# A change to a kernel

A Trainium2 kernel in raw Bass. Each change is traced through the code before it is run; then its result is given, and at the end why.

## The inputs

From the reference program:

~~~python
kernel_name = 'mk_xattn_seq_d4_seqx_r2_4af5ff'
~~~

The reference program's inputs, by name, type and shape:

~~~text
x: float32 [2, 2048, 512]
ctx_2048: float32 [2, 77, 1024]
mask_S_fk1: float32 [2048]
mask_S_fk0: float32 [2048]
L0_xattn_Wq: float32 [512, 1024]
L0_xattn_Wk: float32 [1024, 1024]
L0_xattn_Wv: float32 [1024, 1024]
L0_xattn_Wo: float32 [1024, 512]
L0_xattn_bo: float32 [512]
L0_xattn_token_indices_A: int32 [2]
L0_xattn_token_indices_B: int32 [2]
L1_xattn_wq: float32 [512, 512]
L1_xattn_wk: float32 [1024, 128]
L1_xattn_wv: float32 [1024, 128]
L1_xattn_wo: float32 [512, 512]
L1_xattn_norm_w: float32 [512]
L2_xattn_Wq: float32 [512, 1024]
L2_xattn_Wk: float32 [1024, 1024]
L2_xattn_Wv: float32 [1024, 1024]
L2_xattn_Wo: float32 [1024, 512]
L2_xattn_bo: float32 [512]
L2_xattn_token_indices_A: int32 [2]
L2_xattn_token_indices_B: int32 [2]
L3_xattn_wq: float32 [512, 512]
L3_xattn_wk: float32 [1024, 128]
L3_xattn_wv: float32 [1024, 128]
L3_xattn_wo: float32 [512, 512]
L3_xattn_norm_w: float32 [512]
~~~

## The kernel

This version passes the check below. Parts that the changes do not touch are left out, as marked.

~~~python
from contextlib import ExitStack
import numpy as np
import concourse.bass as bass
from concourse import mybir
ALU = mybir.AluOpType
ACT = mybir.ActivationFunctionType
X = mybir.AxisListType.X
F32 = mybir.dt.float32
F32R = mybir.dt.float32r
I32 = mybir.dt.int32
P = 128
ROUNDS = 2
BATCH, ROWS, C = 2, 2048, 512
TOK, CTX = 77, 1024
HEADS = 16
DENSE_D, GROUP_D, KV_HEADS = 64, 32, 4
INNER = HEADS * DENSE_D
KEYS = HEADS * TOK
TILES = ROWS // P
CT, XT = C // P, CTX // P
# ... lines 21 to 39 left out
GROUP_CHUNKS = [range(g * 4 * TOK // P, ((g + 1) * 4 * TOK - 1) // P + 1) for g in range(KV_HEADS)]
FIRST_SLOT = [sum(len(x) for x in GROUP_CHUNKS[:g]) for g in range(KV_HEADS + 1)]
SLOTS = FIRST_SLOT[KV_HEADS]
def window_start(p):
    return p * 2 * TOK // P * P
WINDOW_AT = [0]
for _p in range(PAIRS):
    WINDOW_AT.append(WINDOW_AT[-1] + (-(-(_p + 1) * 2 * TOK // P)) * P - window_start(_p))
def build(nc, x, ctx_t, mask_a, mask_b, d_wq_t, d_wk, d_wv, d_wo, d_bo, d_idx,
          g_wq, g_wk, g_wv, g_wo, g_norm, ident_c, half_c, quarter_c, member_c, select_c, spread_c, token_c, out):
    ctx = ExitStack()
    with ctx:
        def sem(name):
            return ctx.enter_context(nc.semaphore(name))
# ... lines 54 to 59 left out
        select = sb("select", [TOK, TOK + P], F32R)
        spread = sb("spread", [P, KV_HEADS * P], F32R)
        norm_sb = sb("norm_sb", [P, CT])
        ctx_sb = sb("ctx_sb", [P, XT, BATCH * TOK])
        x_ring = sb("x_ring", [P, TILES, C])
        wst = [sb("wst0", [P, XT, C])]
        with ExitStack() as s:
            wst.append(sb("wst1", [P, XT, C], F32, s))
# ... lines 68 to 70 left out
        sb("wst1_place", [P, XT, C])
        small = sb("small", [P, 88])
        banks = ctx.enter_context(nc.psum_tensor("banks", [P, 8, BANK], F32))
# ... lines 74 to 78 left out
        with ExitStack() as s:
# ... lines 80 to 83 left out
            gk = sb("gk", [P, KV_HEADS, 2, BATCH, 4 * TOK], F32R, s)
            gv = sb("gv", [P, BATCH, SLOTS, 2, P], F32R, s)
        with ExitStack() as s:
            select_raw = sb("select_raw", [TOK, TOK + P], F32, s)
            spread_raw = sb("spread_raw", [P, KV_HEADS * P], F32, s)
# ... lines 89 to 123 left out
        with ExitStack() as s:
            sb("gxt_place", [P, 2 * CT * 2 * P], F32, s)
            k1 = sb("k1", [P, 2, BATCH * TOK], F32R, s)
            v1 = sb("v1", [P, BATCH, 2, P], F32R, s)
# ... lines 128 to 131 left out
        g_sum = [small[:, 16:32], small[:, 0:16]]
        g_rcp_of = [small[:, 32:48], small[:, 56:72]]
        g_row_max = small[:, 72:88]
        ssq = small[:, 48:50]
        rms = small[:, 50:52]
        mean_sq = small[:, 52:54]
        exponent = small[:, 54:56]
        x_mid = nc.dram_tensor("x_mid", [BATCH, TILES, P, C], F32, kind="Internal").ap()
        const_in = sem("const_in")
        passed = sem("passed")
        stage_done = sem("stage_done")
        x_there = sem("x_there")
        x_in = [sem(f"x_in{i}") for i in range(TILES)]
        x_out = [sem(f"x_out{i}") for i in range(TILES)]
        xs_ready = sem("xs_ready")
        x_updated = sem("x_updated")
        w_in = [sem("w_in0"), sem("w_in1")]
        gw_in = sem("gw_in")
        aux_in = sem("aux_in")
        proj_done, proj_read = sem("proj_done"), sem("proj_read")
        kbd_ready, vbd_ready, zero_done = sem("kbd_ready"), sem("vbd_ready"), sem("zero_done")
        kt_raw, kt_hi_made, kt_lo_made = sem("kt_raw"), sem("kt_hi_made"), sem("kt_lo_made")
        vt_raw, vt_hi_made, vt_lo_made = sem("vt_raw"), sem("vt_hi_made"), sem("vt_lo_made")
        bias_link = sem("bias_link")
        d_xt_raw, d_xt_hi, d_xt_lo = sem("d_xt_raw"), sem("d_xt_hi"), sem("d_xt_lo")
        d_scores, d_biased, d_max = sem("d_scores"), sem("d_biased"), sem("d_max")
        d_shifted, d_exp, d_sum, d_rcp = sem("d_shifted"), sem("d_exp"), sem("d_sum"), sem("d_rcp")
        d_probs, d_bo_added = sem("d_probs"), sem("d_bo_added")
        d_pt_raw, d_pt_hi, d_pt_lo = sem("d_pt_raw"), sem("d_pt_hi"), sem("d_pt_lo")
        d_out = sem("d_out")
        consts_raw = sem("consts_raw")
        g_proj, kv_hi, kv_lo = sem("g_proj"), sem("kv_hi"), sem("kv_lo")
        k_spread, k_built = sem("k_spread"), sem("k_built")
        v_spread, v_built = sem("v_spread"), sem("v_built")
        wq_hi, wq_lo, wo_hi, wo_lo = sem("wq_hi"), sem("wq_lo"), sem("wo_hi"), sem("wo_lo")
        exponent_set = sem("exponent_set")
        g_sq, g_var, g_rms, g_xn = sem("g_sq"), sem("g_var"), sem("g_rms"), sem("g_xn")
        g_xt_raw, g_xt_hi, g_xt_lo = sem("g_xt_raw"), sem("g_xt_hi"), sem("g_xt_lo")
        g_q, g_qt_hi, g_qt_lo = sem("g_q"), sem("g_qt_hi"), sem("g_qt_lo")
        g_scores, g_max, g_shifted, g_exp = sem("g_scores"), sem("g_max"), sem("g_shifted"), sem("g_exp")
        g_sum_done, g_rcp, g_probs = sem("g_sum_done"), sem("g_rcp"), sem("g_probs")
# ... lines 173 to 178 stand in the diff
            eng.wait_ge(stage_done, 4 * STAGES * rnd + 4 * (n + 1))
            eng.sem_inc(passed, 1)
        def sweep(eng, first, last, loops, step):
            i = first
            for lo, hi in loops:
                while i < lo:
                    step(i, i)
                    i += 1
                with eng.Fori(0, (hi - lo) // UNROLL) as j:
                    for u in range(UNROLL):
                        step(UNROLL * j + (lo + u), lo + u)
                i = hi
            while i <= last:
                step(i, i)
                i += 1
        def there(i, d, lo=0, n=TILES):
            return not isinstance(i, int) or lo <= i + d < n
        def duo(m, d):
            return there(m, d, 0, ALL_DUOS)
        def product(pe, dst, pairs, first=True, last=True, check=True):
            n = 3 * len(pairs)
            at = 0
            for (a_hi, a_lo), (b_hi, b_lo) in pairs:
                for a, b in ((a_hi, b_hi), (a_hi, b_lo), (a_lo, b_hi)):
                    mm = pe.matmul(dst, a, b, start=first and at == 0, stop=last and at == n - 1,
                                   skip_group_check=not check)
                    at += 1
            return mm
        GROUPS = [(ct, h0, nh) for ct in range(CT) for h0, nh in S_BANKS]
        KT_BANKS = (0, 1, 2, 6)
        VT_BANKS = (3, 4, 5)
        HALF = len(GROUPS) // 2
        def key_table_pe(pe, visit, numbers):
            for n in numbers:
                ct, h0, nh = GROUPS[n]
                if n >= len(KT_BANKS):
                    pe.wait_ge(kt_lo_made, visit * len(GROUPS) + n - len(KT_BANKS) + 1)
                for p in range(h0 // 2, (h0 + nh) // 2):
                    at = (p - h0 // 2) * 2 * TOK
                    mm = pe.matmul(banks[:, KT_BANKS[n % 4], at:at + 2 * TOK], wst[0][:, p, ct * P:(ct + 1) * P],
                                   k_bd[:, p, :], start=True, stop=True)
                mm.then_inc(kt_raw, 1)
        def value_table_pe(pe, visit):
            pe.wait_ge(vbd_ready, visit + 1)
            for c in range(CHUNKS):
                if c >= len(VT_BANKS):
                    pe.wait_ge(vt_lo_made, visit * CHUNKS + c - len(VT_BANKS) + 1)
                for p in pairs_of(c):
                    at = WINDOW_AT[p] + c * P - window_start(p)
# ... lines 228 to 233 stand in the diff
            def turn_x(i, u):
                pe.wait_ge(xs_ready, g0 + i + 1)
                for ct in range(CT):
                    mm = pe.transpose(banks[:, 6, ct * P:(ct + 1) * P], xs[:, u % 2, ct * P:(ct + 1) * P], ident[:, :])
                mm.then_inc(d_xt_raw, 1)
            def step(i, u):
                g = g0 + i
                if there(i, -2):
                    if isinstance(i, int) and i == 2:
                        pe.wait_ge(vt_lo_made, CHUNKS * (visit + 1))
                    pe.wait_ge(d_probs, g - 1)
                    for k, (c0, ncs) in enumerate(T_BANKS):
                        if there(i, -3):
                            pe.wait_ge(d_pt_lo, 3 * g - 8 + k)
                        for c in range(c0, c0 + ncs):
                            mm = pe.transpose(banks[0:rows_of(c), 3 + k, (c - c0) * P:(c - c0 + 1) * P],
                                              probs[:, u % 2, c * P:c * P + rows_of(c)], ident[:, :])
                        mm.then_inc(d_pt_raw, 1)
                if isinstance(i, int) and i == TILES and b < BATCH - 1:
                    pe.wait_ge(kbd_ready, visit + 2)
                    pe.wait_ge(d_biased, 3 * (g0 + TILES))
# ... lines 255 to 260 stand in the diff
                        if there(i, -1):
                            pe.wait_ge(d_biased, 3 * g - 2 + k)
                        cols = slice(h0 * TOK, (h0 + nh) * TOK)
                        product(pe, banks[:, k, 0:nh * TOK],
                                [((xt_hi[:, u % 2, ct, :], xt_lo[:, u % 2, ct, :]), (kt_hi[:, ct, cols], kt_lo[:, ct, cols]))
                                 for ct in range(CT)]).then_inc(d_scores, 1)
                if there(i, 1, 1):
                    turn_x(i + 1, u + 1)
                if there(i, -2):
                    if there(i, -3) or b:
                        pe.wait_ge(x_updated, a0 + i - 2)
                    for c in range(CHUNKS):
                        if c % 4 == 0:
                            pe.wait_ge(d_pt_lo, 3 * g - 5 + c // 4)
                        r = rows_of(c)
                        mm = product(pe, banks[:, 7, :], [((pt_hi[0:r, c, :], pt_lo[0:r, c, :]), (vt_hi[0:r, c, :], vt_lo[0:r, c, :]))],
# ... lines 277 to 328 stand in the diff
                d = d0 + m
                for k, (h0, nh) in enumerate(S_BANKS):
                    if side == 0 and duo(m, -1):
                        pe.wait_ge(g_shifted, 6 * d - 2 + k)
                    if side == 1:
                        pe.wait_ge(g_shifted, 6 * d + 1 + k)
                    for grp in range(h0 // 4, -(-(h0 + nh) // 4)):
                        lo, hi = max(h0, 4 * grp), min(h0 + nh, 4 * grp + 4)
                        cols = slice((lo - 4 * grp) * TOK, (hi - 4 * grp) * TOK)
                        own = slice(side * P, (side + 1) * P)
                        mm = product(pe, banks[:, k, (lo - h0) * TOK:(hi - h0) * TOK],
                                     [((qt_hi[:, u % 2, grp, own], qt_lo[:, u % 2, grp, own]),
                                       (gk[:, grp, 0, u // DUOS, cols], gk[:, grp, 1, u // DUOS, cols]))])
                    mm.then_inc(g_scores, 1)
            def turn_probs(t, side, before):
                pe.wait_ge(g_probs, t + 1)
                for k, (c0, ncs) in enumerate(T_BANKS):
                    if before:
                        pe.wait_ge(g_pt_lo, 3 * t - 2 + k)
                    for c in range(c0, c0 + ncs):
                        mm = pe.transpose(banks[0:rows_of(c), 3 + k, (c - c0) * P:(c - c0 + 1) * P],
                                          g_pr[:, side, c * P:c * P + rows_of(c)], ident[:, :])
                    mm.then_inc(g_pt_raw, 1)
            def step(m, u):
                d = d0 + m
                if duo(m, 0):
                    pe.wait_ge(g_qt_lo, 2 * d + 2)
                    if isinstance(m, int) and m == 0:
                        pe.wait_ge(k_built, KV_HEADS * (rnd + 1))
# ... lines 358 to 370 stand in the diff
                        mm = product(pe, banks[:, 6 + g // 2, g % 2 * 2 * P:(g % 2 + 1) * 2 * P],
                                     [((gq_hi[:, ct, g * P:(g + 1) * P], gq_lo[:, ct, g * P:(g + 1) * P]),
# ... lines 373 to 380 stand in the diff
                    pe.wait_ge(g_pt_lo, 6 * d)
                    for g in range(KV_HEADS):
                        if g % 2 == 0:
                            if duo(m, 1):
                                pe.wait_ge(g_qt_lo, 2 * d + 3 + g // 2)
                            elif duo(m, -2):
                                pe.wait_ge(x_updated, a0 + 2 * m - 3 + g // 2)
                        mm = product(pe, banks[:, 6 + g // 2, g % 2 * 2 * P:(g % 2 + 1) * 2 * P],
                                     [((gv[0:rows_of(c), (u - 1) // DUOS, FIRST_SLOT[g] + n, 0, :],
                                         gv[0:rows_of(c), (u - 1) // DUOS, FIRST_SLOT[g] + n, 1, :]),
                                       (gpt_hi[0:rows_of(c), c, :], gpt_lo[0:rows_of(c), c, :]))
                                      for n, c in enumerate(GROUP_CHUNKS[g])])
                        if g % 2:
                            mm.then_inc(g_o, 1)
                if isinstance(m, int) and m == 0:
                    pe.wait_ge(v_built, BATCH * V_LOADS * (rnd + 1))
                if duo(m, 0):
                    turn_probs(2 * d, 0, duo(m, -1))
                if duo(m, 2):
                    pe.wait_ge(g_xn, d + 3)
                    if duo(m, 0):
                        pe.wait_ge(g_shifted, 6 * d + 5)
                    for side in range(2):
                        for ct in range(CT):
                            mm = pe.transpose(banks[:, side, ct * P:(ct + 1) * P], xn[:, side, ct * P:(ct + 1) * P], ident[:, :])
                        mm.then_inc(g_xt_raw, 1)
                if duo(m, -1):
                    if isinstance(m, int) and m == 1:
                        pe.wait_ge(wo_lo, rnd + 1)
                    pe.wait_ge(g_ot_lo, 2 * d)
                    for side in range(2):
# ... lines 412 to 429 stand in the diff
                             (bo_sb, d_bo[bass.ds(rnd, 1)].rearrange("r p n -> p (r n)"))):
                act.dma_start(dst[:, :], src).then_inc(aux_in, 16)
            for n in range(4):
                for t in range(4 * n, 4 * n + 4):
                    act.wait_ge(proj_done, 16 * rnd + t + 1)
                    act.activation((k_t if t < PAIRS else v_t)[:, t % PAIRS, :], banks[:, t % 8, 0:BATCH * TOK],
                                   ACT.Copy).then_inc(proj_read, 1)
                act.dma_start(wst[n % 2][:, :, :], parts[n + 2]).then_inc(w_in[n % 2], 16)
        def key_table_act(act, visit, numbers):
            for n in numbers:
                ct, h0, nh = GROUPS[n]
                act.wait_ge(kt_raw, visit * len(GROUPS) + n + 1)
                act.activation(kt_hi[:, ct, h0 * TOK:(h0 + nh) * TOK], banks[:, KT_BANKS[n % 4], 0:nh * TOK],
                               ACT.Copy).then_inc(kt_hi_made, 1)
        def dense_act(act, rnd, b):
            visit = rnd * BATCH + b
            g0 = visit * TILES
            def xt_part(i, u):
                act.wait_ge(d_xt_raw, g0 + i + 1)
                if there(i, -2):
                    act.wait_ge(d_scores, 3 * (g0 + i) - 3)
                act.activation(xt_hi[:, u % 2, :, :].rearrange("p t n -> p (t n)"), banks[:, 6, :],
                               ACT.Copy).then_inc(d_xt_hi, 1)
            def step(i, u):
                g = g0 + i
# ... lines 455 to 460 left out
                if isinstance(i, int) and i == TILES and b < BATCH - 1:
                    key_table_act(act, visit + 1, range(HALF))
                if isinstance(i, int) and i == TILES + 1 and b < BATCH - 1:
# ... lines 464 to 472 left out
            for c in range(CHUNKS):
                r = rows_of(c)
                act.wait_ge(vt_raw, visit * CHUNKS + c + 1)
                act.activation(vt_hi[0:r, c, :], banks[0:r, VT_BANKS[c % 3], :], ACT.Copy).then_inc(vt_hi_made, 1)
            sweep(act, 0, TILES + 1, [TILE_LOOP], step)
        def copy_probs(act, k, bank, dst):
            c0, ncs = T_BANKS[k]
            full = ncs if rows_of(c0 + ncs - 1) == P else ncs - 1
            ins = act.activation(dst[:, c0:c0 + full, :], banks[:, bank, 0:full * P].rearrange("p (c n) -> p c n", n=P), ACT.Copy)
            if full < ncs:
                c, r = c0 + full, rows_of(c0 + full)
                ins = act.activation(dst[0:r, c, :], banks[0:r, bank, full * P:ncs * P], ACT.Copy)
            return ins
        def rest_of_probs(dve, k, bank, hi, lo):
            c0, ncs = T_BANKS[k]
            full = ncs if rows_of(c0 + ncs - 1) == P else ncs - 1
            at = slice(c0, c0 + full)
            ins = dve.tensor_tensor(lo[:, at, :], banks[:, bank, 0:full * P].rearrange("p (c n) -> p c n", n=P),
                                    hi[:, at, :].bitcast(F32), ALU.subtract)
            if full < ncs:
                c, r = c0 + full, rows_of(c0 + full)
                ins = dve.tensor_tensor(lo[0:r, c, :], banks[0:r, bank, full * P:ncs * P],
# ... lines 495 to 498 left out
        def ring(m, u, k):
            return slot((2 * m + k) % TILES if isinstance(m, int) else 2 * m + (k - TILES * (u // DUOS)))
        def group_act(act, rnd, x0):
# ... lines 502 to 509 left out
            def step(m, u):
# ... lines 511 to 515 left out
                if duo(m, 1):
                    for half_of in range(2):
                        act.wait_ge(g_q, 2 * d + 3 + half_of)
                        act.activation(qt_hi[:, (u + 1) % 2, 2 * half_of:2 * half_of + 2, :],
                                       banks[:, 6 + half_of, :].rearrange("p (g n) -> p g n", g=2), ACT.Copy).then_inc(g_qt_hi, 1)
                for half_of in range(2):
                    if duo(m, -1):
                        act.wait_ge(g_o, 2 * d - 1 + half_of)
                        act.activation(ot_hi[:, 2 * half_of:2 * half_of + 2, :],
                                       banks[:, 6 + half_of, :].rearrange("p (g n) -> p g n", g=2), ACT.Copy).then_inc(g_ot_hi, 1)
# ... lines 526 to 537 left out
                if duo(m, 2):
                    for side in range(2):
                        act.wait_ge(g_xt_raw, 2 * d + 5 + side)
                        act.activation(duo_columns(gxt_hi[:, :, :], side), banks[:, side, :].rearrange("p (t n) -> p t n", t=CT),
                                       ACT.Copy).then_inc(g_xt_hi, 1)
                if duo(m, 3):
                    act.wait_ge(g_rms, d + 4)
                    act.sem_inc(passed, 1)
                    for side in range(2):
                        ins = act.activation(xn[:, side, :], ring(m, u, 6 + side), ACT.Copy, scale=rms[:, side:side + 1])
                    ins.then_inc(g_xn, 1)
            act.wait_ge(gw_in, 80 * rnd + 80)
            for ct in range(CT):
                act.activation(gq_hi[:, ct, :], wst[1][:, ct, :], ACT.Copy, scale=norm_sb[:, ct:ct + 1]).then_inc(wq_hi, 1)
            step(-3, -3)
            act.wait_ge(g_proj, 3 * rnd + 1)
# ... lines 554 to 560 stand in the diff
        BIAS_LINKS = 20
        def bias_dve(dve, rnd):
            links = 0
            def linked(ins):
                nonlocal links
                links += 1
                ins.then_inc(bias_link, 1)
                dve.wait_ge(bias_link, BIAS_LINKS * rnd + links)
            dve.wait_ge(aux_in, 80 * rnd + 80)
            linked(dve.tensor_copy(idx_f[:, 0:4], idx_i[:, :]))
            linked(dve.tensor_scalar(idx_f[:, 4:8], idx_f[:, 0:4], float(TOK), None, ALU.add))
            for n in range(8):
                linked(dve.tensor_scalar(hot[:, n, :], tok_sb[:, :], idx_f[:, n:n + 1], None, ALU.is_equal))
            for n, m in ((0, 1), (0, 4), (0, 5), (2, 3), (2, 6), (2, 7)):
# ... lines 575 to 577 left out
            def outer(dst, s, n):
                mask = m_sb[:, s, :].unsqueeze(2).broadcast_to([P, TILES, TOK])
                token = hot[:, n, :].unsqueeze(1).broadcast_to([P, TILES, TOK])
# ... lines 581 to 586 left out
        def block_diagonal_k(dve, rnd, b):
            dve.tensor_tensor(k_bd[:, :, :].rearrange("p q (h k) -> p q h k", k=TOK),
                              k_t[:, :, b * TOK:(b + 1) * TOK].unsqueeze(2).broadcast_to([P, PAIRS, 2, TOK]),
                              half[:, :].unsqueeze(1).unsqueeze(3).broadcast_to([P, PAIRS, 2, TOK]),
                              ALU.mult).then_inc(kbd_ready, 1)
        def block_diagonal_v(dve, rnd, b):
            dve.wait_ge(zero_done, rnd * BATCH + b + 1)
            for p in range(PAIRS):
                at = WINDOW_AT[p] + 2 * TOK * p - window_start(p)
                ins = dve.tensor_tensor(v_bd[:, at:at + 2 * TOK].rearrange("p (h k) -> p h k", k=TOK),
                                        v_t[:, p, b * TOK:(b + 1) * TOK].unsqueeze(1).broadcast_to([P, 2, TOK]),
                                        half[:, :].unsqueeze(2).broadcast_to([P, 2, TOK]), ALU.mult)
            ins.then_inc(vbd_ready, 1)
        def key_table_dve(dve, visit, numbers):
            for n in numbers:
                ct, h0, nh = GROUPS[n]
                cols = slice(h0 * TOK, (h0 + nh) * TOK)
                dve.wait_ge(kt_hi_made, visit * len(GROUPS) + n + 1)
                dve.tensor_tensor(kt_lo[:, ct, cols], banks[:, KT_BANKS[n % 4], 0:nh * TOK], kt_hi[:, ct, cols].bitcast(F32),
                                  ALU.subtract).then_inc(kt_lo_made, 1)
        def slot(i):
            return x_ring[:, i, :] if isinstance(i, int) else x_ring[:, bass.ds(i, 1), :].rearrange("p a n -> p (a n)")
        def heads3(ap, nh):
            return ap.rearrange("p (h k) -> p h k", h=nh)
        def dense_dve(dve, rnd, b):
            visit = rnd * BATCH + b
            g0, a0 = visit * TILES, (rnd * 2 * BATCH + b) * TILES
            def xt_rest(i, u):
                dve.wait_ge(d_xt_hi, g0 + i + 1)
                dve.tensor_tensor(xt_lo[:, u % 2, :, :].rearrange("p t n -> p (t n)"), banks[:, 6, :],
                                  xt_hi[:, u % 2, :, :].rearrange("p t n -> p (t n)").bitcast(F32), ALU.subtract).then_inc(d_xt_lo, 1)
            def step(i, u):
                g = g0 + i
# ... lines 620 to 628 left out
                if isinstance(i, int) and i == TILES and b < BATCH - 1:
                    key_table_dve(dve, visit + 1, range(HALF))
                if isinstance(i, int) and i == TILES + 1 and b < BATCH - 1:
                    block_diagonal_v(dve, rnd, b + 1)
                    key_table_dve(dve, visit + 1, range(HALF, len(GROUPS)))
                if there(i, 0):
                    bias = bias8[:, i, :] if isinstance(i, int) else bias8[:, bass.ds(i, 1), :].rearrange("p a n -> p (a n)")
                    for k, (h0, nh) in enumerate(S_BANKS):
                        dve.wait_ge(d_scores, 3 * g + k + 1)
                        dve.tensor_tensor(heads3(pr[:, h0 * TOK:(h0 + nh) * TOK], nh), heads3(banks[:, k, 0:nh * TOK], nh),
                                          bias.unsqueeze(1).broadcast_to([P, nh, TOK]), ALU.add).then_inc(d_biased, 1)
                if there(i, 1, 1):
                    xt_rest(i + 1, u + 1)
                if there(i, 0):
                    wide = heads3(pr, HEADS)
                    dve.wait_ge(d_biased, 3 * g + 3)
                    dve.tensor_reduce(row_max, wide, X, ALU.max).then_inc(d_max, 1)
                    dve.wait_ge(d_max, g + 1)
                    dve.tensor_tensor(wide, wide, row_max.unsqueeze(2).broadcast_to([P, HEADS, TOK]),
# ... lines 648 to 653 left out
                    dve.tensor_tensor(wide, wide, row_rcp.unsqueeze(2).broadcast_to([P, HEADS, TOK]),
                                      ALU.mult).then_inc(d_probs, 1)
                if isinstance(i, int) and i == TILES - 2 and b < BATCH - 1:
                    block_diagonal_k(dve, rnd, b + 1)
            if b == 0:
                dve.wait_ge(proj_read, 16 * rnd + PAIRS)
                block_diagonal_k(dve, rnd, b)
                dve.wait_ge(proj_read, 16 * rnd + 2 * PAIRS)
                block_diagonal_v(dve, rnd, b)
                key_table_dve(dve, visit, range(len(GROUPS)))
            xt_rest(0, 0)
            for c in range(CHUNKS):
                r = rows_of(c)
                dve.wait_ge(vt_hi_made, visit * CHUNKS + c + 1)
                dve.tensor_tensor(vt_lo[0:r, c, :], banks[0:r, VT_BANKS[c % 3], :], vt_hi[0:r, c, :].bitcast(F32),
                                  ALU.subtract).then_inc(vt_lo_made, 1)
# ... lines 670 to 678 stand in the diff
                        rows = banks[0:r, bank, c % 2 * 2 * P:(c % 2 + 1) * 2 * P].rearrange("p (a n) -> p a n", a=2)
                        for g in range(KV_HEADS):
                            if c not in GROUP_CHUNKS[g]:
                                continue
                            s0 = FIRST_SLOT[g] + c - GROUP_CHUNKS[g][0]
                            ins = dve.tensor_tensor(gv[0:r, b, s0, :, :].rearrange("p a (r n) -> p a r n", r=4),
                                                    rows[:, :, g * GROUP_D:(g + 1) * GROUP_D].unsqueeze(2).broadcast_to([r, 2, 4, GROUP_D]),
                                                    member[0:r, s0, :].unsqueeze(1).unsqueeze(3).broadcast_to([r, 2, 4, GROUP_D]),
                                                    ALU.mult)
                    ins.then_inc(v_built, 1)
            def shift(t, side):
                for k, (h0, nh) in enumerate(S_BANKS):
                    scores = heads3(banks[:, k, 0:nh * TOK], nh)
                    top = g_row_max[:, h0:h0 + nh]
# ... lines 693 to 695 left out
                    dve.tensor_tensor(heads3(g_pr[:, side, h0 * TOK:(h0 + nh) * TOK], nh), scores,
                                      top.unsqueeze(2).broadcast_to([P, nh, TOK]), ALU.subtract).then_inc(g_shifted, 1)
# ... lines 698 to 702 left out
            def probs_rest(t, side):
                for k in range(len(T_BANKS)):
                    dve.wait_ge(g_pt_hi, 3 * t + k + 1)
                    rest_of_probs(dve, k, 3 + k, duo_columns(gpt_hi[:, :, :], side), duo_columns(gpt_lo[:, :, :], side)).then_inc(g_pt_lo, 1)
            def two_groups(ap, n):
                return ap.rearrange("p (g n) -> p g n", g=n)
            def q_rest(d, u, half_of):
                dve.wait_ge(g_qt_hi, 2 * d + 3 + half_of)
                own = slice(2 * half_of, 2 * half_of + 2)
                dve.tensor_tensor(qt_lo[:, (u + 1) % 2, own, :], two_groups(banks[:, 6 + half_of, :], 2),
                                  qt_hi[:, (u + 1) % 2, own, :].bitcast(F32), ALU.subtract).then_inc(g_qt_lo, 1)
            def step(m, u):
                d = d0 + m
                if duo(m, 0):
# ... lines 717 to 730 stand in the diff
                    for half_of in range(2):
                        own = slice(2 * half_of, 2 * half_of + 2)
                        dve.wait_ge(g_ot_hi, 2 * d - 1 + half_of)
                        dve.tensor_tensor(ot_lo[:, own, :], two_groups(banks[:, 6 + half_of, :], 2),
                                          ot_hi[:, own, :].bitcast(F32), ALU.subtract).then_inc(g_ot_lo, 1)
                if duo(m, 0):
                    denominators(2 * d + 1, 1)
                    probs_rest(2 * d, 0)
                if duo(m, 2):
                    for side in range(2):
                        dve.wait_ge(g_xt_hi, 2 * d + 5 + side)
                        dve.tensor_tensor(duo_columns(gxt_lo[:, :, :], side), two_groups(banks[:, side, :], CT),
                                          duo_columns(gxt_hi[:, :, :], side).bitcast(F32), ALU.subtract).then_inc(g_xt_lo, 1)
                if duo(m, -1):
                    for side in range(2):
                        dve.wait_ge(g_out, 2 * d - 1 + side)
                        own = ring(m, u, side - 2)
                        dve.tensor_tensor(own, banks[:, 6 + side, :], own, ALU.add).then_inc(x_updated, 1)
            for ct in range(CT):
                dve.wait_ge(wq_hi, CT * rnd + ct + 1)
                dve.scalar_tensor_tensor(gq_lo[:, ct, :], wst[1][:, ct, :], norm_sb[:, ct:ct + 1], gq_hi[:, ct, :].bitcast(F32),
                                         ALU.mult, ALU.subtract).then_inc(wq_lo, 1)
            dve.wait_ge(kv_hi, 3 * rnd + 1)
# ... lines 754 to 771 stand in the diff
            def normalise(t, side):
                pool.wait_ge(g_rcp, t + 1)
                wide = heads3(g_pr[:, side, :], HEADS)
                pool.tensor_tensor(wide, wide, g_rcp_of[side].unsqueeze(2).broadcast_to([P, HEADS, TOK]),
                                   ALU.mult).then_inc(g_probs, 1)
            def step(m, u):
                d = d0 + m
                if duo(m, 0):
                    normalise(2 * d, 0)
                    normalise(2 * d + 1, 1)
                if duo(m, 3):
                    pool.wait_ge(g_sq, 2 * d + 8)
                    if duo(m, 2):
                        pool.wait_ge(g_xn, d + 3)
                    pool.sem_inc(passed, 1)
                    pool.tensor_scalar(mean_sq, ssq, 1.0 / C, EPS, ALU.mult, ALU.add).then_inc(g_var, 1)
                    pool.wait_ge(g_var, d + 4)
                    pool.tensor_tensor(rms, mean_sq, exponent, ALU.pow).then_inc(g_rms, 1)
            for m in range(-3, 0):
                step(m, m)
            pool.wait_ge(wo_hi, rnd + 1)
            pool.sem_inc(passed, 1)
            pool.tensor_tensor(go_lo[:, :, :], wst[0][:, 4:8, :], go_hi[:, :, :].bitcast(F32), ALU.subtract).then_inc(wo_lo, 1)
            sweep(pool, 0, ALL_DUOS - 1, DUO_LOOPS, step)
        block = ctx.enter_context(nc.Block())
        @block.tensor
        def _(pe):
# ... lines 799 to 807 stand in the diff
                            mm = pe.matmul(banks[:, t % 8, 0:BATCH * TOK], wst[n % 2][:, kt, m * P:(m + 1) * P],
                                           ctx_sb[:, kt, :], start=kt == 0, stop=kt == XT - 1)
                        mm.then_inc(proj_done, 1)
                for b in range(BATCH):
                    dense_pe(pe, rnd, b)
                stage_end(pe, rnd, 0)
                group_pe(pe, rnd, (rnd * 2 * BATCH + BATCH) * TILES)
                stage_end(pe, rnd, 1)
        @block.scalar
        def _(act):
            act.wait_ge(consts_raw, 16 * 2)
            act.activation(select[:, :], select_raw[:, :], ACT.Copy)
            act.activation(spread[:, :], spread_raw[:, :], ACT.Copy)
            with act.Fori(0, ROUNDS) as rnd:
# ... lines 822 to 838 left out
        def _(pool):
            pool.memset(exponent, -0.5).then_inc(exponent_set, 1)
            pool.wait_ge(exponent_set, 1)
            with pool.Fori(0, ROUNDS) as rnd:
                for b in range(BATCH):
# ... lines 844 to 847 left out
                    for i in range(TILES):
# ... lines 849 to 858 left out
                        if i == 3 and b == BATCH - 1:
                            pool.wait_ge(vt_raw, BATCH * CHUNKS * (rnd + 1))
                            pool.sem_inc(passed, 1)
                            for dst, src in ((kv_weights(0), of_round(g_wk, rnd)), (kv_weights(1), of_round(g_wv, rnd)),
                                             (wst[0][:, 4:8, :], of_round(g_wo, rnd)), (wst[1][:, 0:4, :], of_round(g_wq, rnd)),
                                             (norm_sb[:, :], g_norm[bass.ds(rnd, 1)].rearrange("r p n -> p (r n)"))):
                                pool.dma_start(dst, src).then_inc(gw_in, 16)
                stage_end(pool, rnd, 0)
                group_pool(pool, rnd)
                stage_end(pool, rnd, 1)
        @block.sync
        def _(sp):
            sp.dma_start(ctx_sb[:, :, :], ctx_t.rearrange("(t p) n -> p t n", p=P)).then_inc(const_in, 16)
            for dst, src in ((ident[:, :], ident_c), (half[:, :], half_c), (quarter[:, :], quarter_c), (member[:, :, :], member_c)):
                sp.dma_start(dst, src).then_inc(const_in, 16)
            sp.dma_start(select_raw[:, :], select_c).then_inc(consts_raw, 16)
# ... lines 875 to 881 stand in the diff
                sp.wait_ge(x_in[i], 16 * s + 16)
                sp.sem_inc(x_there, 1)
            for i in range(TILES - AHEAD):
                announce(i, 0)
            def stage(s, dst, src, src_ready=None):
                def load(i):
                    sp.wait_ge(x_out[i], 16 * s + 16)
                    sp.dma_start(x_ring[:, i, :], src[i]).then_inc(x_in[i], 16)
                for i in range(TILES):
                    sp.wait_ge(x_updated, TILES * s + i + 1)
                    sp.dma_start(dst[i], x_ring[:, i, :]).then_inc(x_out[i], 16)
                    if src is not None and i >= 1:
                        load(i - 1)
                    if i < AHEAD:
                        announce(i + TILES - AHEAD, s)
                    elif src is not None:
# ... lines 898 to 902 left out
            with sp.Fori(1, ROUNDS * 2 - 1) as t:
# ... lines 904 to 907 left out
            for i in range(TILES):
                sp.wait_ge(x_out[i], 16 * ROUNDS * 4)
def constants():
# ... lines 911 to 915 left out
    return {
# ... lines 917 to 921 left out
        "spread_c": np.concatenate([(rows[:, None] == g * GROUP_D + rows[None, :] % GROUP_D).astype(np.float32)
                                    for g in range(KV_HEADS)], axis=1),
        "token_c": np.ascontiguousarray(np.broadcast_to(np.arange(TOK, dtype=np.float32), (P, TOK))),
    }
def kernel(**inputs):
# ... lines 927 to 935 left out
    arrays = {
# ... lines 937 to 947 left out
        "g_wk": both_g("wk"),
        "g_wv": both_g("wv"),
# ... lines 950 to 960 left out
~~~

## The check

Each version is built for the chip and then run in the instruction-level simulator with its race detector on. The run must end, and the outputs must be finite and agree with the reference within bounds. A version can fail by a data race, a semaphore race, a deadlock, NaN or inf, wrong values, a read of memory that it has not written, or a refusal by the build. The simulator fills memory that was never written with NaN and refuses most reads of bytes that still belong to an earlier tile. The race detector takes semaphore waits and drains, with what follows from them, as order. Queue order serves between TensorE's matmuls and transposes, except in the row-tile case below; on another engine it does not order a compute instruction's write after an earlier compute instruction's read, whatever the distance. It also counts as data races, when nothing orders them, two engines on one PSUM bank and 32-partition quadrant, reads included; two matmuls from different row tiles of one tiling mode into one bank and quadrant; and two Pool instructions in which different Q7 cores both read or both write the same 16 partitions, the cores being counted from each operand's start partition. A wait on an engine's compute instruction covers its earlier compute instructions. Most reads of SBUF or PSUM bytes last written under another tensor's name are refused, padding included.

## Change 1, to the kernel above

~~~diff
--- before.py
+++ after.py
@@ -173,6 +173,7 @@
         g_pt_raw, g_pt_hi, g_pt_lo = sem("g_pt_raw"), sem("g_pt_hi"), sem("g_pt_lo")
         g_o, g_ot_hi, g_ot_lo = sem("g_o"), sem("g_ot_hi"), sem("g_ot_lo")
         g_out = sem("g_out")
+        W_LOADS = (64, 48)
         STAGES = 2
         def stage_end(eng, rnd, n):
             eng.drain().then_inc(stage_done, 1)
@@ -228,6 +229,17 @@
                     mm = pe.matmul(banks[0:rows_of(c), VT_BANKS[c % 3], :], v_bd[:, at:at + rows_of(c)], wst[1][:, p, :],
                                    start=p == pairs_of(c)[0], stop=p == pairs_of(c)[-1])
                 mm.then_inc(vt_raw, 1)
+        def group_project_k(pe, rnd):
+            pe.wait_ge(gw_in, 80 * rnd + 80)
+            for kt in range(XT):
+                mm = pe.matmul(banks[:, 2, 0:BATCH * TOK], kv_weights(0)[:, kt, :], ctx_sb[:, kt, :], start=kt == 0, stop=kt == XT - 1)
+            mm.then_inc(g_proj, 1)
+        def group_project_v(pe):
+            for b in range(BATCH):
+                for kt in range(XT):
+                    mm = pe.matmul(banks[0:TOK, b, 0:P], ctx_sb[:, kt, b * TOK:(b + 1) * TOK], kv_weights(1)[:, kt, :],
+                                   start=kt == 0, stop=kt == XT - 1)
+                mm.then_inc(g_proj, 1)
         def dense_pe(pe, rnd, b):
             visit = rnd * BATCH + b
             g0, a0 = visit * TILES, (rnd * 2 * BATCH + b) * TILES
@@ -255,6 +267,11 @@
                     key_table_pe(pe, visit + 1, range(HALF))
                 if isinstance(i, int) and i == TILES + 1 and b < BATCH - 1:
                     key_table_pe(pe, visit + 1, range(HALF, len(GROUPS)))
+                if isinstance(i, int) and i == TILES and b == BATCH - 1:
+                    pe.wait_ge(d_biased, 3 * (g0 + TILES))
+                    group_project_k(pe, rnd)
+                if isinstance(i, int) and i == TILES + 1 and b == BATCH - 1:
+                    group_project_v(pe)
                 if there(i, 0):
                     pe.wait_ge(d_xt_lo, g + 1)
                     for k, (h0, nh) in enumerate(S_BANKS):
@@ -277,52 +294,39 @@
                                      first=c == 0, last=c == CHUNKS - 1)
                     mm.then_inc(d_out, 1)
             if b == 0:
-                pe.wait_ge(w_in[0], 48 * rnd + 48)
+                pe.wait_ge(w_in[0], W_LOADS[0] * (rnd + 1))
                 pe.wait_ge(kbd_ready, visit + 1)
                 pe.wait_ge(proj_read, 16 * rnd + 16)
                 key_table_pe(pe, visit, range(len(GROUPS)))
             pe.wait_ge(kt_lo_made, len(GROUPS) * (visit + 1))
             turn_x(0, 0)
             if b == 0:
-                pe.wait_ge(w_in[1], 48 * rnd + 48)
+                pe.wait_ge(w_in[1], W_LOADS[1] * (rnd + 1))
             value_table_pe(pe, visit)
             sweep(pe, 0, TILES + 1, [TILE_LOOP], step)
+        K_BANKS = (5, 2, 3, 4)
         V_BANKS = 3
         V_LOADS = CHUNKS // 2
-        def v_load(b, n):
-            return 3 + (b * V_LOADS + n) % V_BANKS, b * V_LOADS + n
         def kv_weights(n):
             return wst[0][:, 2 * n:2 * n + 2, :].rearrange("p a n -> p (a n)").rearrange("p (t n) -> p t n", t=XT)
         def group_pe(pe, rnd, a0):
             d0 = rnd * ALL_DUOS
-            def project():
-                pe.wait_ge(gw_in, 80 * rnd + 80)
-                wk, wv = kv_weights(0), kv_weights(1)
-                for kt in range(XT):
-                    mm = pe.matmul(banks[:, 2, 0:BATCH * TOK], wk[:, kt, :], ctx_sb[:, kt, :], start=kt == 0, stop=kt == XT - 1)
-                mm.then_inc(g_proj, 1)
-                for b in range(BATCH):
-                    for kt in range(XT):
-                        mm = pe.matmul(banks[0:TOK, 3 + b, 0:P], ctx_sb[:, kt, b * TOK:(b + 1) * TOK], wv[:, kt, :],
-                                       start=kt == 0, stop=kt == XT - 1)
-                    mm.then_inc(g_proj, 1)
             def spread_k():
+                pe.wait_ge(kv_lo, 3 * rnd + 1)
                 for g in range(KV_HEADS):
-                    if g == 0:
-                        pe.wait_ge(kv_lo, 3 * rnd + 1)
-                    pe.matmul(banks[:, (5, 6, 7, 2)[g], 0:2 * BATCH * TOK], spread[:, g * P:(g + 1) * P],
+                    pe.matmul(banks[:, K_BANKS[g], 0:2 * BATCH * TOK], spread[:, g * P:(g + 1) * P],
                               k1[:, :, :].rearrange("p a n -> p (a n)"), start=True, stop=True).then_inc(k_spread, 1)
-            def spread_v(b):
-                pe.wait_ge(kv_lo, 3 * rnd + 3)
-                if b == 0:
-                    pe.wait_ge(k_built, KV_HEADS * rnd + 1)
-                for n in range(V_LOADS):
-                    bank, at = v_load(b, n)
-                    if at >= V_BANKS:
+            def spread_v(numbers):
+                for at in numbers:
+                    b, n = at // V_LOADS, at % V_LOADS
+                    if at < V_BANKS:
+                        pe.wait_ge(k_built, KV_HEADS * rnd + (3, 4, 4)[at])
+                    else:
                         pe.wait_ge(v_built, BATCH * V_LOADS * rnd + at - V_BANKS + 1)
                     for c in (2 * n, 2 * n + 1):
                         r = rows_of(c)
-                        mm = pe.matmul(banks[0:r, bank, c % 2 * 2 * P:(c % 2 + 1) * 2 * P], select[:, c * P % TOK:c * P % TOK + r],
+                        mm = pe.matmul(banks[0:r, 3 + at % V_BANKS, c % 2 * 2 * P:(c % 2 + 1) * 2 * P],
+                                       select[:, c * P % TOK:c * P % TOK + r],
                                        v1[0:TOK, b, :, :].rearrange("p a n -> p (a n)"), start=True, stop=True)
                     mm.then_inc(v_spread, 1)
             def scores(m, u, side):
@@ -358,13 +362,14 @@
                     if duo(m, 1):
                         pe.wait_ge(g_xt_lo, 2 * d + 4)
                     scores(m, u, 0)
+                if isinstance(m, int) and m == 0:
+                    spread_v(range(6, 9))
                 if duo(m, -1):
                     turn_probs(2 * d - 1, 1, True)
                 if duo(m, 1):
                     pe.wait_ge(g_xt_lo, 2 * d + 4)
                     if isinstance(m, int) and m == -1:
                         pe.wait_ge(wq_lo, CT * (rnd + 1))
-                        pe.wait_ge(k_built, KV_HEADS * rnd + 3)
                     for g in range(KV_HEADS):
                         if g % 2 == 0 and duo(m, -2):
                             pe.wait_ge(x_updated, a0 + 2 * m - 3 + g // 2)
@@ -373,8 +378,10 @@
                                        (gxt_hi[:, ct, :], gxt_lo[:, ct, :])) for ct in range(CT)])
                         if g % 2:
                             mm.then_inc(g_q, 1)
+                        if isinstance(m, int) and m == -1 and g % 2:
+                            spread_v(range(0, 3) if g == 1 else range(3, 5))
                 if isinstance(m, int) and m == 0:
-                    spread_v(1)
+                    spread_v(range(9, BATCH * V_LOADS))
                 if duo(m, 0):
                     scores(m, u, 1)
                 if duo(m, -1):
@@ -412,18 +419,19 @@
                         own = slice(side * P, (side + 1) * P)
                         product(pe, banks[:, 6 + side, :], [((ot_hi[:, ct, own], ot_lo[:, ct, own]), (go_hi[:, ct, :], go_lo[:, ct, :]))
                                                             for ct in range(CT)]).then_inc(g_out, 1)
-            project()
+            pe.wait_ge(kv_lo, 3 * rnd + 3)
             step(-2, -2)
             spread_k()
             step(-1, -1)
-            spread_v(0)
+            spread_v(range(5, 6))
             sweep(pe, 0, ALL_DUOS, DUO_LOOPS, step)
         def of_round(w, rnd):
             return w[bass.ds(rnd, 1)].rearrange("r (t p) n -> p (r t) n", p=P)
         def dense_project_act(act, rnd):
             parts = [of_round(w, rnd)[:, :, q * C:(q + 1) * C] for w in (d_wk, d_wv) for q in range(2)]
             parts += [of_round(d_wq_t, rnd), of_round(d_wo, rnd)]
-            act.dma_start(wst[0][:, :, :], parts[0]).then_inc(w_in[0], 16)
+            for cols in (slice(0, 2 * P), slice(2 * P, 4 * P)):
+                act.dma_start(wst[0][:, :, cols], parts[0][:, :, cols]).then_inc(w_in[0], 16)
             act.dma_start(wst[1][:, :, :], parts[1]).then_inc(w_in[1], 16)
             for dst, src in ((tok_sb, token_c), (idx_i, d_idx[bass.ds(rnd, 1)].rearrange("r p n -> p (r n)")),
                              (m_sb[:, 0, :], mask_a), (m_sb[:, 1, :], mask_b),
@@ -554,7 +562,7 @@
             act.activation(k1[:, 0, :], banks[:, 2, 0:BATCH * TOK], ACT.Copy).then_inc(kv_hi, 1)
             for b in range(BATCH):
                 act.wait_ge(g_proj, 3 * rnd + b + 2)
-                act.activation(v1[0:TOK, b, 0, :], banks[0:TOK, 3 + b, 0:P], ACT.Copy).then_inc(kv_hi, 1)
+                act.activation(v1[0:TOK, b, 0, :], banks[0:TOK, b, 0:P], ACT.Copy).then_inc(kv_hi, 1)
             step(-2, -2)
             act.activation(go_hi[:, :, :], wst[0][:, 4:8, :], ACT.Copy).then_inc(wo_hi, 1)
             sweep(act, -1, ALL_DUOS, DUO_LOOPS, step)
@@ -670,9 +678,10 @@
             sweep(dve, 0, TILES + 2, [TILE_LOOP], step)
         def group_dve(dve, rnd):
             d0 = rnd * ALL_DUOS
-            def build_v(b):
-                for n in range(V_LOADS):
-                    bank, at = v_load(b, n)
+            def build_v(numbers):
+                for at in numbers:
+                    b, n = at // V_LOADS, at % V_LOADS
+                    bank = 3 + at % V_BANKS
                     dve.wait_ge(v_spread, BATCH * V_LOADS * rnd + at + 1)
                     for c in (2 * n, 2 * n + 1):
                         r = rows_of(c)
@@ -717,14 +726,22 @@
                     shift(2 * d, 0)
                 if duo(m, -1):
                     probs_rest(2 * d - 1, 1)
+                if isinstance(m, int) and m == 0:
+                    build_v(range(6, 8))
                 if duo(m, 1):
                     q_rest(d, u, 0)
+                if isinstance(m, int) and m == -1:
+                    build_v(range(0, 3))
                 if duo(m, 0):
                     denominators(2 * d, 0)
+                if isinstance(m, int) and m == 0:
+                    build_v(range(8, 9))
                 if duo(m, 1):
                     q_rest(d, u, 1)
+                if isinstance(m, int) and m == -1:
+                    build_v(range(3, 5))
                 if isinstance(m, int) and m == 0:
-                    build_v(1)
+                    build_v(range(9, BATCH * V_LOADS))
                 if duo(m, 0):
                     shift(2 * d + 1, 1)
                 if duo(m, -1):
@@ -754,18 +771,18 @@
             dve.tensor_tensor(k1[:, 1, :], banks[:, 2, 0:BATCH * TOK], k1[:, 0, :].bitcast(F32), ALU.subtract).then_inc(kv_lo, 1)
             for b in range(BATCH):
                 dve.wait_ge(kv_hi, 3 * rnd + b + 2)
-                dve.tensor_tensor(v1[0:TOK, b, 1, :], banks[0:TOK, 3 + b, 0:P], v1[0:TOK, b, 0, :].bitcast(F32),
+                dve.tensor_tensor(v1[0:TOK, b, 1, :], banks[0:TOK, b, 0:P], v1[0:TOK, b, 0, :].bitcast(F32),
                                   ALU.subtract).then_inc(kv_lo, 1)
             step(-2, -2)
             for g in range(KV_HEADS):
                 dve.wait_ge(k_spread, KV_HEADS * rnd + g + 1)
                 dve.tensor_tensor(gk[:, g, :, :, :].rearrange("p a b (r k) -> p (a b) r k", k=TOK),
-                                  banks[:, (5, 6, 7, 2)[g], 0:2 * BATCH * TOK].rearrange("p (b k) -> p b k", k=TOK).unsqueeze(2)
+                                  banks[:, K_BANKS[g], 0:2 * BATCH * TOK].rearrange("p (b k) -> p b k", k=TOK).unsqueeze(2)
                                   .broadcast_to([P, 2 * BATCH, 4, TOK]),
                                   quarter[:, :].unsqueeze(1).unsqueeze(3).broadcast_to([P, 2 * BATCH, 4, TOK]),
                                   ALU.mult).then_inc(k_built, 1)
             step(-1, -1)
-            build_v(0)
+            build_v(range(5, 6))
             sweep(dve, 0, ALL_DUOS, DUO_LOOPS, step)
         def group_pool(pool, rnd):
             d0 = rnd * ALL_DUOS
@@ -799,9 +816,12 @@
             pe.wait_ge(const_in, 16 * 5)
             with pe.Fori(0, ROUNDS) as rnd:
                 for n in range(4):
-                    pe.wait_ge(w_in[n % 2], 48 * rnd + 16 * (n // 2 + 1))
                     for m in range(4):
                         t = 4 * n + m
+                        if n == 0:
+                            pe.wait_ge(w_in[0], W_LOADS[0] * rnd + 16 * (m // 2 + 1))
+                        elif m == 0:
+                            pe.wait_ge(w_in[n % 2], W_LOADS[n % 2] * (rnd + 1) - 16 * (1 + (n < 2)))
                         if t >= 8:
                             pe.wait_ge(proj_read, 16 * rnd + t - 7)
                         for kt in range(XT):
@@ -875,7 +895,7 @@
             sp.dma_start(spread_raw[:, :], spread_c).then_inc(consts_raw, 16)
             x_t = x.rearrange("b (t p) n -> b t p n", p=P)
             out_t = out.rearrange("b (t p) n -> b t p n", p=P)
-            sp.wait_ge(w_in[0], 48)
+            sp.wait_ge(w_in[0], W_LOADS[0])
             for i in range(TILES):
                 sp.dma_start(x_ring[:, i, :], x_t[0, i]).then_inc(x_in[i], 16)
             def announce(i, s):
~~~

### Trace

1. Hunks in order.
   - `W_LOADS = (64, 48)`: per-round totals of `w_in[0]` and `w_in[1]`.
   - `group_project_k` and `group_project_v`: bank 2 and banks 0, 1, `ctx_sb`, `kv_weights`, `g_proj`.
   - `dense_pe` step: calls them at i == TILES and TILES + 1 of the last batch.
   - Dense start waits rewritten with `W_LOADS`; `K_BANKS = (5, 2, 3, 4)`; `v_load` and `project` removed; `spread_v` takes numbers and waits on `k_built` or `v_built`.
   - PE group step: `spread_v` split over m = -1 and m = 0; the `k_built` wait before the q product goes.
   - PE group prologue: `kv_lo` wait of 3 before step(-2).
   - `dense_project_act`: `parts[0]` becomes two DMAs, both on `w_in[0]`.
   - Act and DVE read banks 0, 1 for v; DVE builds v in new pieces and k from `K_BANKS`.
   - PE projection waits on `w_in` changed; the SP wait becomes `W_LOADS[0]`.

2. Names and constants. `kv_weights` is defined after `group_project_k` in the text, but both sit in `build` and the name is looked up only when `@block.tensor` runs. CHUNKS = ceil(1232/128) = 10, so `V_LOADS` = 5 and there are 10 v spreads, numbers 0 to 9. The ranges 0-2, 3-4, 5, 6-8, 9 cover each once on PE. DVE has 0-2, 3-4, 5, 6-7, 8, 9: each once, in the same order.

3. Do the projections in the dense tail overwrite live banks? Bank 2 last held scores, read by the DVE bias add with `.then_inc(d_biased, 1)`. `pe.wait_ge(d_biased, 3 * (g0 + TILES))` covers all three banks of the last tile, hence banks 0, 1 and 2. The tail's transposes use banks 3-5 and its output uses bank 7. The weights are ordered by `pe.wait_ge(gw_in, 80 * rnd + 80)`, the sum of the five pool loads. In its block at i == 3 the pool waits only for `vt_raw` of the last batch before loading, so that wait forms no cycle. Act waits on `g_proj` before touching the banks, and DVE on `kv_hi`, which Act's copies raise.

4. Step(-2) transposes x into banks 0 and 1, where v was projected. The new `pe.wait_ge(kv_lo, 3 * rnd + 3)` follows DVE's last subtract, which itself follows Act's copy through `kv_hi`. Closed. DVE makes those three subtracts before its step(-2), so PE is not held by work placed later.

5. k spreads go to banks 5, 2, 3, 4. Bank 2 is free by the same `kv_lo` wait; 3, 4 and 5 were last used in the dense stage, before `stage_end`. At m = -1 q now has 6 and 7 to itself, so the removed wait `k_built` 3 protected nothing that remains. Scores at m = 0 write bank 2 after `pe.wait_ge(k_built, KV_HEADS * (rnd + 1))`.

6. v spreads: number 0 uses bank 3, built by g = 2, wait 3; number 1 uses bank 4, built by g = 3, wait 4; number 2 uses bank 5, built by g = 0, wait 4. Number 3 waits `v_built` 1, number 4 waits 2, number 5 waits 3. At m = 0 numbers 6, 7, 8 wait 4, 5, 6, and number 9 waits 7. Each is the build of the bank's previous user.

7. Is there a cycle? At m = -1 PE does q g = 0, 1, spreads 0-2, q g = 2, 3, then spreads 3, 4. DVE does `q_rest` 0, builds 0-2, `q_rest` 1, builds 3, 4. PE's waits 1 and 2 are met by builds 0 and 1, which need only spreads already issued. At m = 0 PE issues side 0 scores, then 6-8. DVE's `shift` needs only those scores; spread 8 needs build 5, done before m = 0. Build 8 follows `denominators`, which needs the printed side 0 shift and Act's exponentials, whose lines are left out. Number 9 needs build 6, before `q_rest` 0. `turn_probs` on banks 3-5 follows the wait for `v_built` 10. No cycle in the printed lines.

8. Weight counts. Round 0 of `w_in[0]`: 32 from the two halves, 16 for `parts[2]`, 16 for `parts[4]`, total 64. `w_in[1]`: 48. The PE wait at n = 1 is 48 - 32 = 16, at n = 2 it is 64 - 16 = 48, at n = 3 it is 48 - 16 = 32. Dense waits are 64 and 48. In round 1 each base adds 64 or 48. All totals agree.

9. The wait at n = 0 needs more than a total. Act issues back to back:
   `for cols in (slice(0, 2 * P), slice(2 * P, 4 * P)):`
   `act.dma_start(wst[0][:, :, cols], parts[0][:, :, cols]).then_inc(w_in[0], 16)`.
   PE then does `pe.wait_ge(w_in[0], W_LOADS[0] * rnd + 16 * (m // 2 + 1))`, which is 16 for m = 0 and 32 for m = 2 in round 0. At m = 0 the matmul reads `wst[0][:, kt, 0:P]`, written by the first DMA. Can 16 be reached without it? Nothing stands between the two starts, so both may be in flight. "DMA: Bandwidth & Descriptors" in the Trainium skill says completion is not FIFO per issuing engine, and that two DMAs in flight on one semaphore can fill each other's count: some SDMA engines post for the second while others still owe the first. The value 16 can be a mixture, or wholly the second half's.

10. Does anything else order the first half before PE's read? PE's earlier waits are `const_in` in round 0 and `stage_done` between rounds; neither covers a load issued after them. `sp.wait_ge(w_in[0], W_LOADS[0])` waits for 64 and belongs to SP. So the wait at 16 has two candidate increments, in both rounds (80 in round 1, over a base of 64). The preceding version had only one load outstanding per `w_in`: `parts[n + 2]` is issued after Act's `proj_done` waits, and PE had passed the earlier value by then. `gw_in`, `aux_in`, `const_in` and `consts_raw` carry several DMAs, but their printed waits are for the full sum.

11. The wait at 32 for m = 2 is sound: `parts[2]` is issued only after `proj_done` 4, so 32 requires both halves. The fault is confined to the wait at 16, met at the first projection matmul. The read of an unlanded half is a consequence of the same ambiguity.

12. Weighing: bank reuse, spread counts and engine order close in steps 3 to 7. The one open fault is the intermediate wait on a semaphore shared by two unordered DMAs, at the start of round 0. The forecast is a semaphore race; a data race on `wst[0]` is the second way the same fault could be named.

Verdict before the run: it fails with a semaphore race (chance of passing: 7 in 100).

### Result

The version failed with a semaphore race.

~~~text
SemaphoreRace: PE (I-63) waits for semaphore $138 w_in0 >= 16, which can be met by Activation (I-5374) (incremented it to 16) and also by Activation (I-5379) (incremented it to 32): on hardware the wait may pass after either.
~~~

## Trying a fix

Steps 9 to 11 found this fault. PE's wait for `w_in0 >= 16` is the m = 0 case; Activation I-5374 and I-5379 are likely the first and second half of `parts[0]`. The repair has to give the first half a count of its own, keeping both the split load and the early start.

~~~diff
--- before.py
+++ after.py
@@ -147,4 +147,5 @@
         x_updated = sem("x_updated")
         w_in = [sem("w_in0"), sem("w_in1")]
+        w_half = sem("w_half")
         gw_in = sem("gw_in")
         aux_in = sem("aux_in")
@@ -174,5 +175,5 @@
         g_o, g_ot_hi, g_ot_lo = sem("g_o"), sem("g_ot_hi"), sem("g_ot_lo")
         g_out = sem("g_out")
-        W_LOADS = (64, 48)
+        W_LOADS = (48, 48)
         STAGES = 2
         def stage_end(eng, rnd, n):
@@ -431,6 +432,6 @@
             parts = [of_round(w, rnd)[:, :, q * C:(q + 1) * C] for w in (d_wk, d_wv) for q in range(2)]
             parts += [of_round(d_wq_t, rnd), of_round(d_wo, rnd)]
-            for cols in (slice(0, 2 * P), slice(2 * P, 4 * P)):
-                act.dma_start(wst[0][:, :, cols], parts[0][:, :, cols]).then_inc(w_in[0], 16)
+            for cols, landed in ((slice(0, 2 * P), w_half), (slice(2 * P, 4 * P), w_in[0])):
+                act.dma_start(wst[0][:, :, cols], parts[0][:, :, cols]).then_inc(landed, 16)
             act.dma_start(wst[1][:, :, :], parts[1]).then_inc(w_in[1], 16)
             for dst, src in ((tok_sb, token_c), (idx_i, d_idx[bass.ds(rnd, 1)].rearrange("r p n -> p (r n)")),
@@ -819,7 +820,7 @@
                     for m in range(4):
                         t = 4 * n + m
-                        if n == 0:
-                            pe.wait_ge(w_in[0], W_LOADS[0] * rnd + 16 * (m // 2 + 1))
-                        elif m == 0:
+                        if n == 0 and m == 0:
+                            pe.wait_ge(w_half, 16 * rnd + 16)
+                        elif m == (2 if n == 0 else 0):
                             pe.wait_ge(w_in[n % 2], W_LOADS[n % 2] * (rnd + 1) - 16 * (1 + (n < 2)))
                         if t >= 8:
~~~

Each half now has its own semaphore. At m = 0 only the first half can give `w_half` 16; at m = 2 only the second can give `w_in[0]` 16, since `parts[2]` follows `proj_done` 4. The later waits are 32 and 48, and SP's is 48. The new risks are one more semaphore, a left-out wait on `w_in`, and a later fault that this early failure hid; the printed bank and spread order closes, so passing is likely. Chance of passing: 86 in 100.

The patched version passed the check.

The pass confirms that the two early waits, each with one load behind it, cure the fault; the patched version was not run on a chip. It keeps the split load and the start at m = 0, gives up none of the change, and costs one semaphore. The totals of `w_in[0]` return to 48 a round. The run did not test the hunks singly, and no other printed place shows the same slip.

## Why change 1 failed

The deciding rule is the one behind the message: where two DMAs raise one semaphore, an increment that a wait did not count must be ordered after the wait, or after the increments that the wait counted; the second half's increment was ordered after neither. The Trainium skill's page "DMA: Bandwidth & Descriptors" gives the hardware reason, as step 9 tells. Before the change, `parts[0]` was a single load, so the first wait of a round on `w_in[0]` had one load behind it.

A chip could be harmed: the same page reports stale partitions read in this pattern on trn2. This kernel on a chip: not run.

The trace in hindsight. The forecast before the run was right. Step 9 decided it, by setting the two starts beside the wait for 16 and asking which load supplies the count; step 10 found no other order before the read. The counts of step 8 hold when recounted, and so does step 11. The patch leaves the bank, spread and build code alone, and the patched version passed, which supports steps 3 to 7; step 7 leaned on left-out exponential lines.

To carry over. When one DMA is split so that a consumer can start on the first piece, check that every increment of the semaphore that the early wait does not count is ordered after that wait, or after the increments that it counts; a correct total does not make the intermediate value mean that the first piece landed.
